# Output buffering of the squared-sum step in the node phase of a hand-synchronised GNN layer

A Trainium2 kernel in raw Bass, reviewed for correctness before it was run.

## The reference

~~~python
import numpy as np
import jax
import jax.numpy as jnp
def _softmax(x, axis=-1):
    return jax.nn.softmax(x, axis=axis)
def _gelu(x):
    return jax.nn.gelu(x, approximate=True)
def _silu(x):
    return jax.nn.silu(x)
def _sigmoid(x):
    return jax.nn.sigmoid(x)
def _layernorm(x, axis=-1, eps=1e-05):
    m = jnp.mean(x, axis=axis, keepdims=True)
    v = jnp.var(x, axis=axis, keepdims=True)
    return (x - m) / jnp.sqrt(v + eps)
def _scatter_add(tgt, idx, src, axis=0):
    return tgt.at[idx].add(src)
def _segment_sum(src, seg, n):
    return jax.ops.segment_sum(src, seg, n)
kernel_name = 'mk_gnn_resnorm_d1_gnn_r64_a62aba'
def setup_inputs(seed: int=0):
    np.random.seed(seed)
    _w = jnp.asarray
    def _rec_inputs():
        import jax
        import jax.numpy as jnp
        _gk = jax.random.key(seed)
        x = -0.0003713 + 1 * jax.random.normal(jax.random.fold_in(_gk, 1), (100000, 128), jnp.float32)
        src = jax.random.randint(jax.random.fold_in(_gk, 2), (50000,), 0, 100000, jnp.int32)
        dst = jnp.minimum((100000 * jax.random.uniform(jax.random.fold_in(_gk, 3), (50000,)) ** 2.0).astype(jnp.int32), 99999)
        _o = jnp.argsort(dst, stable=True)
        src = src[_o]
        dst = dst[_o]
        edge_attr_64 = 0.000155561 + 1.00019 * jax.random.normal(jax.random.fold_in(_gk, 11), (50000, 64), jnp.float32)
        return (x, src, dst, edge_attr_64)
    x, src, dst, edge_attr_64 = _rec_inputs()
    def _L0_gnn_setup():
        import jax, jax.numpy as jnp
        import numpy as np
        N, E, D, ED = (100000, 9375, 128, 64)
        RMS_EPS = 1.1920929e-07
        DEG_POWER = 0.5
        key = jax.random.key(seed)
        ks = jax.random.split(key, 12)
        s = 0.05
        return {'x': jax.random.normal(ks[0], (N, D), jnp.float32), 'edge_index': jax.random.randint(ks[1], (2, E), 0, N, jnp.int32), 'edge_attr': jax.random.normal(ks[2], (E, ED), jnp.float32), 'W1n': jax.random.normal(ks[3], (D, D), jnp.float32) * s, 'b1n': jnp.zeros((D,), jnp.float32), 'W2n': jax.random.normal(ks[4], (D, D), jnp.float32) * s, 'b2n': jnp.zeros((D,), jnp.float32), 'W1e': jax.random.normal(ks[5], (ED, D), jnp.float32) * s, 'b1e': jnp.zeros((D,), jnp.float32), 'W2e': jax.random.normal(ks[6], (D, D), jnp.float32) * s, 'b2e': jnp.zeros((D,), jnp.float32), 'gin_eps': jnp.float32(0.0), 'rms_w': jnp.ones((D,), jnp.float32)}
    _L0_gnn_all = _L0_gnn_setup()
    _L0_gnn_in = {k: v for k, v in _L0_gnn_all.items() if k in ('W1n', 'b1n', 'W2n', 'b2n', 'W1e', 'b1e', 'W2e', 'b2e', 'gin_eps', 'rms_w')}
    del _L0_gnn_all
    return {'x': x, 'src': src, 'dst': dst, 'edge_attr_64': edge_attr_64, 'L0_gnn_W1n': _L0_gnn_in['W1n'], 'L0_gnn_b1n': _L0_gnn_in['b1n'], 'L0_gnn_W2n': _L0_gnn_in['W2n'], 'L0_gnn_b2n': _L0_gnn_in['b2n'], 'L0_gnn_W1e': _L0_gnn_in['W1e'], 'L0_gnn_b1e': _L0_gnn_in['b1e'], 'L0_gnn_W2e': _L0_gnn_in['W2e'], 'L0_gnn_b2e': _L0_gnn_in['b2e'], 'L0_gnn_gin_eps': _L0_gnn_in['gin_eps'], 'L0_gnn_rms_w': _L0_gnn_in['rms_w']}
def reference(x, src, dst, edge_attr_64, L0_gnn_W1n, L0_gnn_b1n, L0_gnn_W2n, L0_gnn_b2n, L0_gnn_W1e, L0_gnn_b1e, L0_gnn_W2e, L0_gnn_b2e, L0_gnn_gin_eps, L0_gnn_rms_w):
    import jax
    import jax.numpy as jnp
    def _L0_gnn_ref(x, edge_index, edge_attr, W1n, b1n, W2n, b2n, W1e, b1e, W2e, b2e, gin_eps, rms_w):
        import jax, jax.numpy as jnp
        import numpy as np
        N, E, D, ED = (100000, 9375, 128, 64)
        RMS_EPS = 1.1920929e-07
        DEG_POWER = 0.5
        src, dst = (edge_index[0], edge_index[1])
        n = x.shape[0]
        deg = jnp.maximum(jnp.zeros((n,), x.dtype).at[dst].add(1.0), 1.0)
        edge_weight = (deg[src] * deg[dst]) ** (-DEG_POWER)
        edge_msg = jax.nn.relu(edge_attr @ W1e + b1e) @ W2e + b2e
        messages = (x[src] + edge_msg) * edge_weight[:, None]
        agg = jax.ops.segment_sum(messages, dst, num_segments=n)
        combined = (1.0 + gin_eps) * x + agg
        h = jax.nn.relu(combined @ W1n + b1n) @ W2n + b2n
        out = h + x
        out = out * jax.lax.rsqrt(jnp.mean(out * out, axis=-1, keepdims=True) + RMS_EPS) * rms_w
        return out
    edge_index = jnp.stack([src, dst])
    x = _layernorm(x + _L0_gnn_ref(x, edge_index, edge_attr_64, L0_gnn_W1n, L0_gnn_b1n, L0_gnn_W2n, L0_gnn_b2n, L0_gnn_W1e, L0_gnn_b1e, L0_gnn_W2e, L0_gnn_b2e, L0_gnn_gin_eps, L0_gnn_rms_w), axis=-1)
    return x
_drawn_inputs = setup_inputs
def setup_inputs(seed=0):
    import zlib
    import numpy as np
    out = dict(_drawn_inputs(seed))
    spreads = {'L0_gnn_b1n': (0.0, 0.413),
     'L0_gnn_b2n': (0.0, 0.1),
     'L0_gnn_b1e': (0.0, 2.0),
     'L0_gnn_b2e': (0.0, 2.0),
     'L0_gnn_rms_w': (1.0, 0.2)}
    factors = {'edge_attr_64': 6.833, 'L0_gnn_W1e': 6.826, 'L0_gnn_W2e': 5.415}
    for name, (base, spread) in spreads.items():
        noise = np.random.default_rng([zlib.crc32(name.encode()), seed]).standard_normal(out[name].shape)
        drawn = base * np.exp(spread * noise) if base else spread * noise
        out[name] = jnp.asarray(drawn.astype(out[name].dtype))
    for name, factor in factors.items():
        out[name] = (out[name] * factor).astype(out[name].dtype)
    return out
~~~

## The kernel before

This version failed with a data race:

~~~text
RaceCondition: Single-core race (core 0)
WRITE(junk) without proper synchronization with prior op WRITE(junk) which is Activation instruction #1023, but this WRITE is only synchronized with Activation instructions through #1019.
Prior Instruction I-943 : ACT Activation wait:S[res_ready]>=1 out=[dt.float32@junk_set:[[128, 128], [1, 128]], dt.float32@ssq_set:[[8, 128], [1, 1]]] in=[dt.float32@res_set:[[1024, 128], [1, 128]], 0, 1, 0] func=ActivationFunctionType.Square  update:S[ssq_ready]++1
Current Instruction I-944 : ACT Activation out=[dt.float32@junk_set:[[128, 128], [1, 128]], dt.float32@ssq_set+1:[[8, 128], [1, 1]]] in=[dt.float32@res_set+128:[[1024, 128], [1, 128]], 0, 1, 0] func=ActivationFunctionType.Square  update:S[ssq_ready]++1
~~~

~~~python
import concourse.bass as bass
from concourse import mybir
from contextlib import ExitStack
class Count:
    def __init__(self, i, per, base):
        self.i, self.per, self.base = i, per, base
    def __add__(self, k):
        return Count(self.i, self.per, self.base + k)
    def __sub__(self, k):
        return Count(self.i, self.per, self.base - k)
    def __mul__(self, k):
        return Count(self.i, self.per * k, self.base * k)
    def __floordiv__(self, k):
        assert self.per % k == 0
        return Count(self.i, self.per // k, self.base // k)
    def value(self):
        return self.i * self.per + self.base if self.base >= 0 else self.i * self.per - -self.base
def build(nc, x, src, dst, edge_attr, W1n, b1n, W2n, b2n, W1e, b1e, W2e, b2e, gin_eps, rms_w, out):
    f32 = mybir.dt.float32
    bf16 = mybir.dt.bfloat16
    f16 = mybir.dt.float16
    i32 = mybir.dt.int32
    ALU = mybir.AluOpType
    ACT = mybir.ActivationFunctionType
    P = 128
    N, D = x.shape
    E, ED = edge_attr.shape
    RMS_EPS = 1.1920929e-07
    LN_EPS = 1e-05
    TB = 4
    W = TB * P
    TILES = -(-E // P)
    BATCHES = -(-TILES // TB)
    BATCHES += BATCHES % 2
    FULL = E // P
    REST = E - FULL * P
    CH = TB
    assert BATCHES * TB <= CH * P and FULL // P == CH - 1
    NO_NODE = 2 * N
    SKIP = 1000000.0
    HIGH = -(-N // P)
    HIGH += HIGH % 2
    HCH = -(-HIGH // P)
    NPP = N // P
    NREM = N - NPP * P
    BN = 8
    BLOCKS = -(-(NPP + 1) // BN)
    LASTC = NPP - (BLOCKS - 1) * BN
    assert 0 < LASTC < BN
    STEPS = 2 * BLOCKS
    XR = 4
    agg_d = nc.dram_tensor("agg_scratch", (N, D), f32)
    tab_d = nc.dram_tensor("rsqrt_degree_scratch", (HCH * P * P, 1), f32)
    seg_d = nc.dram_tensor("segment_number_scratch", (CH * P * P,), bf16)
    agg_rows = agg_d[:, :]
    tab_rows = tab_d[:, :]
    with ExitStack() as ctx:
        def sb(name, shape, dt=f32):
            return ctx.enter_context(nc.sbuf_tensor(name, shape, dt))
        def sem(name):
            return ctx.enter_context(nc.semaphore(name))
        def sems(name, n):
            return [sem(f"{name}{i}") for i in range(n)]
        ident = sb("ident", [P, P])
        iota_i = sb("iota_i", [P, HIGH], i32)
        iota_h = sb("iota_h", [P, HIGH], f16)
        gidx_i = sb("gidx_i", [P, CH, P], i32)
        gidx = sb("gidx", [P, CH, P])
        ones = sb("ones", [P, P])
        ones_b = sb("ones_b", [P, P], bf16)
        zeros = sb("zeros", [P, 4096])
        w1e = sb("w1e", [ED, D])
        w2e = sb("w2e", [D, D])
        w1n = sb("w1n", [D, D])
        w2n = sb("w2n", [D, D])
        b1e_c = sb("b1e_c", [D, 1])
        b1n_c = sb("b1n_c", [D, 1])
        rms_b = sb("rms_b", [P, D])
        eps1 = sb("eps1", [P, 1])
        bias_f = sb("bias_f", [P, 2, D])
        bias_r = sb("bias_r", [P, 2, D])
        bias_s = sb("bias_s", [P, 2, D])
        bias_p = sb("bias_p", [P, 2, D], bf16)
        bias = sb("bias", [P, 2, TB, D], bf16)
        src_r = sb("src_r", [P, CH, P], i32)
        dst_r = sb("dst_r", [P, CH, P], i32)
        nxt_r = sb("nxt_r", [P, CH, P], i32)
        prv_r = sb("prv_r", [P, CH, P], i32)
        hi_r = sb("hi_r", [P, CH, P], i32)
        lo_r = sb("lo_r", [P, CH, P], i32)
        SRC, SCAT, SEG, RDEG, HI, LO = range(6)
        rows = [sb(f"rows{k}", [P, CH, P]) for k in range(6)]
        cols = [sb(f"cols{k}", [P, CH * P]) for k in range(6)]
        dst_f = sb("dst_f", [P, CH, P])
        nxt_f = sb("nxt_f", [P, CH, P])
        prv_f = sb("prv_f", [P, CH, P])
        new_f = sb("new_f", [P, CH, P])
        fst_f = sb("fst_f", [P, CH, P])
        seg_b = sb("seg_b", [P, CH, P], bf16)
        open_row = sb("open_row", [1, CH * P + 1])
        open_in = sb("open_in", [1, CH * P])
        open_col = sb("open_col", [P, CH])
        oh_hi = sb("oh_hi", [P, 2, TB, HIGH], f16)
        oh_lo = sb("oh_lo", [P, 2, TB, P], f16)
        cnt = sb("cnt", [P, HCH * P])
        tab = sb("tab", [P, HCH * P])
        gat_i = sb("gat_i", [P, 2, TB], i32)
        sca_i = sb("sca_i", [P, 2, TB], i32)
        rdg = sb("rdg", [P, 2, TB])
        ea = sb("ea", [P, 2, TB, ED])
        segq = sb("segq", [P, 2, W], bf16)
        xs = sb("xs", [P, 2, TB, D])
        ds = sb("ds", [P, 2, TB])
        eaT = sb("eaT", [ED, 2, W])
        he = sb("he", [P, 2, W])
        msg = sb("msg", [P, 2, TB, D])
        same = sb("same", [P, 2, TB, P])
        carry = sb("carry", [P, 2, TB, P])
        sums = sb("sums", [P, 2, D])
        scaled = sb("scaled", [P, 2, TB, D])
        xn = sb("xn", [P, XR, BN, D])
        ag = sb("ag", [P, XR, BN, D])
        on = sb("on", [P, 2, BN, D])
        comb = sb("comb", [P, 2, TB, D])
        cT = sb("cT", [P, 2, W])
        hn = sb("hn", [P, 2, W])
        res = sb("res", [P, 2, TB, D])
        rw = sb("rw", [P, 2, TB, D])
        yn = sb("yn", [P, 2, TB, D])
        junk = sb("junk", [P, D])
        ssq = sb("ssq", [P, 2, TB])
        rin = sb("rin", [P, 2, TB])
        rrt = sb("rrt", [P, 2, TB])
        st6 = sb("st6", [P, 2, TB, 6])
        mv = sb("mv", [P, 2, TB, 2])
        vin = sb("vin", [P, 2, TB])
        vrt = sb("vrt", [P, 2, TB])
        ps = [ctx.enter_context(nc.psum_tensor(f"bank{i}", [P, 512], f32)) for i in range(8)]
        zero_set = sem("zero_set")
        consts = sem("consts")
        ident_s = sem("ident_s")
        pads_set = sem("pads_set")
        rows_in = sem("rows_in")
        wts_in = sem("wts_in")
        agg_zeroed = sem("agg_zeroed")
        dchain = sem("dchain")
        achain = sem("achain")
        pchain = sem("pchain")
        lasts_ready = sem("lasts_ready")
        lasts_turned = sem("lasts_turned")
        open_scanned = sem("open_scanned")
        open_turned = sem("open_turned")
        len_ready = sem("len_ready")
        rdeg_ready = sem("rdeg_ready")
        rows_ready = sem("rows_ready")
        cols_turned = sem("cols_turned")
        cols_ready = sem("cols_ready")
        seg_out = sem("seg_out")
        onehot = sem("onehot")
        counted = sem("counted")
        cnt_ready = sem("cnt_ready")
        cnt_turned = sem("cnt_turned")
        tab_inv = sem("tab_inv")
        tab_ready = sem("tab_ready")
        tab_out = sem("tab_out")
        ea_in = sems("ea_in", 2)
        segq_in = sems("segq_in", 2)
        xs_in = sems("xs_in", 2)
        ds_in = sems("ds_in", 2)
        scattered = sems("scattered", 2)
        gidx_ready = sem("gidx_ready")
        sidx_ready = sem("sidx_ready")
        eaT_done = sem("eaT_done")
        eaT_ready = sem("eaT_ready")
        h_done = sem("h_done")
        h_ready = sem("h_ready")
        m_done = sem("m_done")
        msg_ready = sem("msg_ready")
        masks_ready = sem("masks_ready")
        tile_summed = sem("tile_summed")
        sums_ready = sem("sums_ready")
        scaled_ready = sem("scaled_ready")
        xn_in = sems("xn_in", XR)
        ag_in = sems("ag_in", XR)
        out_sent = sems("out_sent", 2)
        xe_ready = sem("xe_ready")
        comb_ready = sem("comb_ready")
        cT_done = sem("cT_done")
        cT_ready = sem("cT_ready")
        hn_done = sem("hn_done")
        hn_ready = sem("hn_ready")
        o_done = sem("o_done")
        res_ready = sem("res_ready")
        rw_ready = sem("rw_ready")
        ssq_ready = sem("ssq_ready")
        rin_ready = sem("rin_ready")
        rrt_ready = sem("rrt_ready")
        y_ready = sem("y_ready")
        vin_ready = sem("vin_ready")
        vrt_ready = sem("vrt_ready")
        fin_ready = sem("fin_ready")
        sp_passed = sem("sp_passed")
        pool_passed = sem("pool_passed")
        dve_passed = sem("dve_passed")
        pe_passed = sem("pe_passed")
        dve_a = sem("dve_a")
        dve_b = sem("dve_b")
        dve_c = sem("dve_c")
        dve_d = sem("dve_d")
        block = ctx.enter_context(nc.Block())
        def at(n):
            return n.value() if isinstance(n, Count) else n
        def need(eng, s, value):
            if not (isinstance(value, int) and value <= 0):
                eng.wait_ge(s, at(value))
        def apart(eng, passed):
            eng.sem_inc(passed, 1)
        def run(eng, total, unroll, step, tail=0, head=1, peel=0):
            rounds = total // unroll - peel
            for n in range(head * unroll):
                step(n, n % unroll)
            with eng.Fori(head, rounds) as i:
                for u in range(unroll):
                    step(Count(i, unroll, u), u)
            for n in range(rounds * unroll, total + tail):
                step(n, n % unroll)
        def live(n, total):
            return not isinstance(n, int) or 0 <= n < total
        def block_loads(B):
            return (B // XR + 1 + (isinstance(B, int) and B == BLOCKS - 1)) * 16
        ZERO_COLS = 32
        ZERO_DMAS = -(-NPP // ZERO_COLS) + 1
        ROW_DMAS = 13
        def index_rows(eng, tile, a, off):
            lo = 1 if off < 0 else 0
            n = 0
            if off < 0:
                eng.dma_start(tile[0:1, 0, 1:P], a[0:P - 1].rearrange("(o c) -> o c", o=1)).then_inc(rows_in, 16)
                eng.dma_start(tile[1:P, 0, :], a[P + off:P * P + off].rearrange("(p c) -> p c", c=P)).then_inc(rows_in, 16)
                n += 2
            span = P * P * (CH - 1)
            eng.dma_start(tile[:, lo:CH - 1, :],
                          a[lo * P * P + off:span + off].rearrange("(k p c) -> p k c", p=P, c=P)).then_inc(rows_in, 16)
            more = FULL - P * (CH - 1)
            eng.dma_start(tile[0:more, CH - 1, :],
                          a[span + off:FULL * P + off].rearrange("(p c) -> p c", c=P)).then_inc(rows_in, 16)
            eng.dma_start(tile[more:more + 1, CH - 1, 0:REST - off],
                          a[FULL * P + off:E].rearrange("(o c) -> o c", o=1)).then_inc(rows_in, 16)
            return n + 3
        x_main = x[0:NPP * P, :].rearrange("(p i) d -> p i d", p=P)
        ag_main = agg_d[0:NPP * P, :].rearrange("(p i) d -> p i d", p=P)
        out_main = out[0:NPP * P, :].rearrange("(p i) d -> p i d", p=P)
        @block.sync
        def _(sp):
            sp.wait_ge(pads_set, 4)
            sent = 0
            for tile, a, off in ((dst_r, dst, 0), (nxt_r, dst, 1), (prv_r, dst, -1), (src_r, src, 0)):
                sent += index_rows(sp, tile, a, off)
            assert 16 * sent == 16 * (ROW_DMAS + 1)
            for o, i in ((w1e[:, :], W1e), (w2e[:, :], W2e), (w1n[:, :], W1n), (w2n[:, :], W2n),
                         (b1e_c[:, :], b1e.rearrange("(p o) -> p o", o=1)),
                         (b1n_c[:, :], b1n.rearrange("(p o) -> p o", o=1)),
                         (rms_b[:, :], rms_w.rearrange("(o d) -> o d", o=1).partition_broadcast(P)),
                         (eps1[:, :], gin_eps.rearrange("(o d) -> o d", o=1).partition_broadcast(P)),
                         (bias_f[:, 0, :], b2e.rearrange("(o d) -> o d", o=1).partition_broadcast(P)),
                         (bias_f[:, 1, :], b2n.rearrange("(o d) -> o d", o=1).partition_broadcast(P))):
                sp.dma_start(o, i).then_inc(wts_in, 16)
            sp.wait_ge(rows_ready, 1)
            sp.dma_start(seg_d[:].rearrange("(k p c) -> p k c", p=P, c=P), seg_b[:, :, :]).then_inc(seg_out, 16)
            sp.wait_ge(seg_out, 16)
            def edge_loads(b, u):
                s = u % 2
                need(sp, eaT_done, b - 1)
                apart(sp, sp_passed)
                if isinstance(b, int) and b * W + W > E:
                    whole = FULL - b * TB
                    sp.dma_start(ea[:, s, 0:whole, :],
                                 edge_attr[b * W:FULL * P, :].rearrange("(j p) d -> p j d", p=P)).then_inc(ea_in[s], 16)
                    sp.dma_start(ea[0:REST, s, whole, :], edge_attr[FULL * P:E, :]).then_inc(ea_in[s], 16)
                else:
                    sp.dma_start(ea[:, s, :, :],
                                 edge_attr[bass.ds(at(b * W), W), :].rearrange("(j p) d -> p j d", p=P)).then_inc(ea_in[s], 16)
                need(sp, masks_ready, b - 1)
                apart(sp, sp_passed)
                sp.dma_start(segq[:, s, :],
                             seg_d[bass.ds(at(b * W), W)].rearrange("(o c) -> o c", o=1).partition_broadcast(P)
                             ).then_inc(segq_in[s], 16)
            run(sp, BATCHES, 2, edge_loads, peel=1)
            for s in range(2):
                sp.wait_ge(scattered[s], 16 * TB * (BATCHES // 2))
            def node_block(B, u):
                s = u % XR
                if live(B - 5, BLOCKS):
                    o = (u - 5) % 2
                    need(sp, fin_ready, (B - 5) * 2 + 2)
                    if isinstance(B, int) and B - 5 == BLOCKS - 1:
                        sp.dma_start(out_main[:, (B - 5) * BN:NPP, :], on[:, o, 0:LASTC, :]).then_inc(out_sent[o], 16)
                        sp.dma_start(out[NPP * P:N, :], on[0:NREM, o, LASTC, :]).then_inc(out_sent[o], 16)
                    else:
                        sp.dma_start(out_main[:, bass.ds(at((B - 5) * BN), BN), :], on[:, o, :, :]).then_inc(out_sent[o], 16)
                if live(B, BLOCKS):
                    need(sp, y_ready, B * 2 - (2 * XR - 2))
                    need(sp, comb_ready, B * 2 - (2 * XR - 2))
                    for t, d, view, s_in in ((xn, x, x_main, xn_in), (ag, agg_d, ag_main, ag_in)):
                        if isinstance(B, int) and B == BLOCKS - 1:
                            sp.dma_start(t[:, s, 0:LASTC, :], view[:, B * BN:NPP, :]).then_inc(s_in[s], 16)
                            sp.dma_start(t[0:NREM, s, LASTC, :], d[NPP * P:N, :]).then_inc(s_in[s], 16)
                        else:
                            sp.dma_start(t[:, s, :, :], view[:, bass.ds(at(B * BN), BN), :]).then_inc(s_in[s], 16)
            run(sp, BLOCKS, XR, node_block, tail=5, head=2)
            for o in range(2):
                blocks = len(range(o, BLOCKS, 2))
                sp.wait_ge(out_sent[o], 16 * (blocks + int((BLOCKS - 1) % 2 == o)))
        @block.gpsimd
        def _(pool):
            pool.memset(zeros[:, :], 0.0).then_inc(zero_set, 1)
            for t, v in ((dst_r, NO_NODE), (nxt_r, NO_NODE), (prv_r, NO_NODE), (src_r, 0)):
                pool.memset(t[:, :, :], v).then_inc(pads_set, 1)
            pool.memset(ident[:, :], 0.0).then_inc(pchain, 1)
            pool.wait_ge(pchain, 1)
            pool.affine_select(out=ident[:, :], in_=ident[:, :], compare_op=ALU.not_equal, fill=1.0, base=0,
                               pattern=[[-1, P]], channel_multiplier=1).then_inc(ident_s, 1)
            pool.iota(iota_i[:, :], pattern=[[1, HIGH]], base=0, channel_multiplier=0).then_inc(consts, 1)
            pool.iota(gidx_i[:, :, :], pattern=[[P * P, CH], [1, P]], base=0, channel_multiplier=P).then_inc(consts, 1)
            pool.memset(ones[:, :], 1.0).then_inc(consts, 1)
            pool.memset(ones_b[:, :], 1.0).then_inc(consts, 1)
            pool.memset(cnt[:, :], 0.0).then_inc(consts, 1)
            pool.memset(ea[:, :, :, :], 0.0).then_inc(consts, 1)
            def gathers(b, u):
                s = u % 2
                if live(b, BATCHES):
                    pool.wait_ge(gidx_ready, at(b + 1))
                    need(pool, msg_ready, b - 1)
                    apart(pool, pool_passed)
                    for j in range(TB):
                        pool.indirect_dma_start(out=xs[:, s, j, :], out_offset=None, in_=x,
                                                in_offset=bass.IndirectOffsetOnAxis(ap=gat_i[:, s, j:j + 1], axis=0)
                                                ).then_inc(xs_in[s], 16)
                    if isinstance(b, int) and b == 0:
                        pool.wait_ge(tab_out, 16)
                    need(pool, masks_ready, b - 1)
                    apart(pool, pool_passed)
                    for j in range(TB):
                        pool.indirect_dma_start(out=ds[:, s, j:j + 1], out_offset=None, in_=tab_rows,
                                                in_offset=bass.IndirectOffsetOnAxis(ap=gat_i[:, s, j:j + 1], axis=0)
                                                ).then_inc(ds_in[s], 16)
                c = b - 2
                if live(c, BATCHES):
                    if isinstance(c, int) and c == 0:
                        pool.wait_ge(agg_zeroed, ZERO_DMAS * 16)
                    pool.wait_ge(sidx_ready, at(c + 1))
                    for j in range(TB):
                        pool.wait_ge(scaled_ready, at(c * TB + j + 1))
                        apart(pool, pool_passed)
                        pool.indirect_dma_start(out=agg_rows,
                                                out_offset=bass.IndirectOffsetOnAxis(ap=sca_i[:, s, j:j + 1], axis=0),
                                                in_=scaled[:, s, j, :], in_offset=None,
                                                bounds_check=N - 1, oob_is_err=False).then_inc(scattered[s], 16)
            run(pool, BATCHES, 2, gathers, tail=2)
            def node_step(n, u):
                if live(n, STEPS):
                    s, xsl, h = u % 2, (u // 2) % XR, (u % 2) * TB
                    B = (n) // 2
                    loads = block_loads(B)
                    pool.wait_ge(xn_in[xsl], at(loads))
                    pool.wait_ge(ag_in[xsl], at(loads))
                    need(pool, cT_done, n - 1)
                    apart(pool, pool_passed)
                    pool.tensor_scalar(comb[:, s, :, :], xn[:, xsl, h:h + TB, :], eps1[:, 0:1], None,
                                       ALU.mult).then_inc(xe_ready, 1)
                    pool.wait_ge(xe_ready, at(n + 1))
                    pool.tensor_tensor(comb[:, s, :, :], comb[:, s, :, :], ag[:, xsl, h:h + TB, :],
                                       ALU.add).then_inc(comb_ready, 1)
                m, s = n - 3, (u - 3) % 2
                if live(m, STEPS):
                    pool.wait_ge(res_ready, at(m + 1))
                    need(pool, y_ready, m - 1)
                    pool.tensor_tensor(rw[:, s, :, :], res[:, s, :, :],
                                       rms_b[:, :].unsqueeze(1).to_broadcast([P, TB, D]), ALU.mult).then_inc(rw_ready, 1)
            run(pool, STEPS, 2 * XR, node_step, tail=3)
        @block.scalar
        def _(act):
            act.wait_ge(zero_set, 1)
            for c in range(0, NPP, ZERO_COLS):
                w = min(ZERO_COLS, NPP - c)
                act.dma_start(ag_main[:, c:c + w, :],
                              zeros[:, 0:w * D].rearrange("p (i d) -> p i d", d=D)).then_inc(agg_zeroed, 16)
            act.dma_start(agg_d[NPP * P:N, :], zeros[0:NREM, 0:D]).then_inc(agg_zeroed, 16)
            act.wait_ge(len_ready, 1)
            act.activation(rows[RDEG][:, :, :], rows[RDEG][:, :, :], ACT.Sqrt).then_inc(rdeg_ready, 1)
            for k in range(6):
                act.wait_ge(cols_turned, k + 1)
                act.activation(cols[k][:, :], ps[4 + k % 2][:, :], ACT.Copy).then_inc(cols_ready, 1)
            act.wait_ge(tab_inv, 1)
            act.activation(tab[:, :], tab[:, :], ACT.Sqrt).then_inc(tab_ready, 1)
            act.wait_ge(tab_ready, 1)
            act.dma_start(tab_d[:, :].rearrange("(c p l) o -> p c (l o)", p=P, l=P),
                          tab[:, :].rearrange("p (c l) -> p c l", l=P)).then_inc(tab_out, 16)
            def tile_out(b, u, j):
                s = u % 2
                t = b * TB + j
                act.wait_ge(tile_summed, at(t + 1))
                act.activation(sums[:, j % 2, :], ps[6 + j % 2][:, 0:D], ACT.Copy).then_inc(sums_ready, 1)
                if j == 0:
                    act.wait_ge(sidx_ready, at(b + 1))
                    need(act, scattered[s], b // 2 * 16 * TB)
                act.activation(scaled[:, s, j, :], ps[6 + j % 2][:, 0:D], ACT.Copy,
                               scale=rdg[:, s, j:j + 1]).then_inc(scaled_ready, 1)
            def edge_step(b, u):
                s = u % 2
                if live(b, BATCHES):
                    act.wait_ge(eaT_done, at(b + 1))
                    need(act, h_done, b - 1)
                    act.activation(eaT[:, s, :], ps[2][0:ED, :], ACT.Copy).then_inc(eaT_ready, 1)
                if live(b - 1, BATCHES):
                    tile_out(b - 1, u - 1, 0)
                if live(b, BATCHES):
                    act.wait_ge(h_done, at(b + 1))
                    need(act, m_done, b - 1)
                    act.activation(he[:, s, :], ps[3][:, :], ACT.Relu, bias=b1e_c[:, 0:1]).then_inc(h_ready, 1)
                if live(b - 1, BATCHES):
                    for j in range(1, TB):
                        tile_out(b - 1, u - 1, j)
            act.wait_ge(wts_in, 160)
            run(act, BATCHES, 2, edge_step, tail=1)
            def node_step(n, u):
                s = u % 2
                if live(n, STEPS):
                    act.wait_ge(cT_done, at(n + 1))
                    need(act, hn_done, n - 1)
                    act.activation(cT[:, s, :], ps[s][:, :], ACT.Copy).then_inc(cT_ready, 1)
                m, s = n - 1, (u - 1) % 2
                if live(m, STEPS):
                    act.wait_ge(hn_done, at(m + 1))
                    need(act, o_done, m - 1)
                    act.activation(hn[:, s, :], ps[2 + s][:, :], ACT.Relu, bias=b1n_c[:, 0:1]).then_inc(hn_ready, 1)
                m, s = n - 3, (u - 3) % 2
                if live(m, STEPS):
                    act.wait_ge(res_ready, at(m + 1))
                    need(act, rin_ready, m - 1)
                    for j in range(TB):
                        act.activation(junk[:, :], res[:, s, j, :], ACT.Square,
                                       accum_out=ssq[:, s, j:j + 1]).then_inc(ssq_ready, 1)
                m, s = n - 4, (u - 4) % 2
                if live(m, STEPS):
                    act.wait_ge(rin_ready, at(m + 1))
                    need(act, y_ready, m - 1)
                    act.activation(rrt[:, s, :], rin[:, s, :], ACT.Sqrt).then_inc(rrt_ready, 1)
                m, s = n - 5, (u - 5) % 2
                if live(m, STEPS):
                    act.wait_ge(vin_ready, at(m + 1))
                    need(act, fin_ready, m - 1)
                    act.activation(vrt[:, s, :], vin[:, s, :], ACT.Sqrt).then_inc(vrt_ready, 1)
            run(act, STEPS, 2 * XR, node_step, tail=6)
        @block.vector
        def _(dve):
            done = [0]
            def link(ins):
                done[0] += 1
                ins.then_inc(dchain, 1)
                dve.wait_ge(dchain, done[0])
            dve.wait_ge(consts, 6)
            dve.tensor_copy(iota_h[:, :], iota_i[:, :])
            link(dve.tensor_copy(gidx[:, :, :], gidx_i[:, :, :]))
            dve.wait_ge(rows_in, 16 * (ROW_DMAS + 1))
            dve.tensor_copy(dst_f[:, :, :], dst_r[:, :, :])
            dve.tensor_copy(nxt_f[:, :, :], nxt_r[:, :, :])
            dve.tensor_scalar(hi_r[:, :, :], dst_r[:, :, :], 7, None, ALU.arith_shift_right)
            dve.tensor_scalar(lo_r[:, :, :], dst_r[:, :, :], P - 1, None, ALU.bitwise_and)
            dve.tensor_copy(rows[SRC][:, :, :], src_r[:, :, :])
            link(dve.tensor_copy(prv_f[:, :, :], prv_r[:, :, :]))
            dve.tensor_copy(rows[HI][:, :, :], hi_r[:, :, :])
            dve.tensor_copy(rows[LO][:, :, :], lo_r[:, :, :])
            dve.tensor_tensor(nxt_f[:, :, :], dst_f[:, :, :], nxt_f[:, :, :], ALU.is_equal)
            link(dve.tensor_tensor(new_f[:, :, :], dst_f[:, :, :], prv_f[:, :, :], ALU.not_equal))
            dve.scalar_tensor_tensor(rows[SCAT][:, :, :], nxt_f[:, :, :], SKIP, dst_f[:, :, :], ALU.mult, ALU.add)
            link(dve.scalar_tensor_tensor(fst_f[:, :, :], gidx[:, :, :], 1.0, new_f[:, :, :], ALU.add, ALU.mult))
            for k in range(CH):
                dve.tensor_tensor_scan(rows[SEG][:, k, :], ones[:, :], new_f[:, k, :], 0.0, ALU.mult, ALU.add)
                last = dve.tensor_tensor_scan(prv_f[:, k, :], ones[:, :], fst_f[:, k, :], 0.0, ALU.mult, ALU.max)
            link(last)
            last = dve.tensor_copy(seg_b[:, :, :], rows[SEG][:, :, :])
            dve.tensor_copy(open_col[:, :], prv_f[:, :, P - 1]).then_inc(lasts_ready, 1)
            link(last)
            dve.memset(open_row[:, 0:1], 0.0)
            dve.wait_ge(lasts_turned, 1)
            link(dve.tensor_copy(open_in[:, :], ps[4][0:1, :]))
            link(dve.tensor_tensor_scan(open_row[:, 1:CH * P + 1], open_in[:, :], open_in[:, :], 0.0,
                                        ALU.max, ALU.max))
            dve.sem_inc(open_scanned, 1)
            dve.wait_ge(open_turned, 1)
            link(dve.tensor_copy(open_col[:, :], ps[5][:, 0:CH]))
            for k in range(CH):
                last = dve.tensor_scalar(fst_f[:, k, :], prv_f[:, k, :], open_col[:, k:k + 1], None, ALU.max)
            link(last)
            link(dve.scalar_tensor_tensor(new_f[:, :, :], fst_f[:, :, :], -1.0, gidx[:, :, :], ALU.mult, ALU.add))
            link(dve.tensor_scalar(new_f[:, :, :], new_f[:, :, :], 2.0, None, ALU.add))
            dve.reciprocal(rows[RDEG][:, :, :], new_f[:, :, :]).then_inc(len_ready, 1)
            dve.sem_inc(rows_ready, 1)
            dve.wait_ge(wts_in, 160)
            link(dve.tensor_scalar(eps1[:, :], eps1[:, :], 1.0, None, ALU.add))
            dve.wait_ge(ident_s, 1)
            for k in range(3):
                link(dve.tensor_copy(bias_p[:, :, :], bias_f[:, :, :]))
                link(dve.tensor_copy(bias_r[:, :, :], bias_p[:, :, :]))
                if k == 0:
                    link(dve.tensor_scalar(bias_s[:, :, :], bias_r[:, :, :], ident[:, k:k + 1], None, ALU.mult))
                else:
                    link(dve.scalar_tensor_tensor(bias_s[:, :, :], bias_r[:, :, :], ident[:, k:k + 1],
                                                  bias_s[:, :, :], ALU.mult, ALU.add))
                link(dve.tensor_tensor(bias_f[:, :, :], bias_f[:, :, :], bias_r[:, :, :], ALU.subtract))
            for j in range(TB):
                last = dve.tensor_copy(bias[:, :, j, :], bias_s[:, :, :])
            link(last)
            dve.wait_ge(cols_ready, 6)
            def count_step(b, u):
                s = u % 2
                need(dve, counted, b - 1)
                for j in range(TB):
                    dve.tensor_scalar(oh_hi[:, s, j, :], iota_h[:, :], cols[HI][:, bass.ds(at(b * TB + j), 1)], None,
                                      ALU.is_equal)
                    dve.tensor_scalar(oh_lo[:, s, j, :], iota_h[:, 0:P], cols[LO][:, bass.ds(at(b * TB + j), 1)], None,
                                      ALU.is_equal).then_inc(onehot, 1)
            run(dve, BATCHES, 2, count_step)
            dve.wait_ge(counted, BATCHES)
            dve.tensor_copy(cnt[:, 0:512], ps[0][:, :])
            dve.tensor_copy(cnt[:, 512:HIGH], ps[1][:, 0:HIGH - 512]).then_inc(cnt_ready, 1)
            dve.wait_ge(cnt_turned, 1)
            dve.tensor_scalar(tab[:, 0:512], ps[4][:, :], 1.0, None, ALU.max)
            link(dve.tensor_scalar(tab[:, 512:HCH * P], ps[5][:, 0:HCH * P - 512], 1.0, None, ALU.max))
            dve.reciprocal(tab[:, :], tab[:, :]).then_inc(tab_inv, 1)
            def gather_indices(b, u):
                dve.tensor_copy(gat_i[:, u % 2, :], cols[SRC][:, bass.ds(at(b * TB), TB)]).then_inc(gidx_ready, 1)
            def edge_step(b, u):
                s = u % 2
                if live(b + 1, BATCHES):
                    need(dve, xs_in[1 - s], (b + 1) // 2 * 16 * TB)
                    need(dve, ds_in[1 - s], (b + 1) // 2 * 16 * TB)
                    gather_indices(b + 1, u + 1)
                need(dve, scattered[s], b // 2 * 16 * TB)
                dve.tensor_copy(sca_i[:, s, :], cols[SCAT][:, bass.ds(at(b * TB), TB)])
                dve.tensor_copy(rdg[:, s, :], cols[RDEG][:, bass.ds(at(b * TB), TB)]).then_inc(sidx_ready, 1)
                dve.wait_ge(segq_in[s], at((b // 2 + 1) * 16))
                need(dve, tile_summed, (b - 1) * TB)
                dve.tensor_scalar(carry[:, s, :, :].rearrange("p j c -> p (j c)"), segq[:, s, :], 0.0,
                                  ident[:, P - 1:P], ALU.is_equal, ALU.mult)
                dve.wait_ge(ds_in[s], at((b // 2 + 1) * 16 * TB))
                for j in range(TB):
                    last = dve.tensor_scalar(same[:, s, j, :], segq[:, s, j * P:(j + 1) * P],
                                             cols[SEG][:, bass.ds(at(b * TB + j), 1)], ds[:, s, j:j + 1],
                                             ALU.is_equal, ALU.mult)
                last.then_inc(masks_ready, 1)
                dve.wait_ge(xs_in[s], at((b // 2 + 1) * 16 * TB))
                dve.wait_ge(m_done, at(b + 1))
                dve.tensor_tensor(msg[:, s, :, :].rearrange("p j d -> p (j d)"), ps[4 + s][:, :],
                                  xs[:, s, :, :].rearrange("p j d -> p (j d)"), ALU.add).then_inc(msg_ready, 1)
            gather_indices(0, 0)
            run(dve, BATCHES, 2, edge_step, peel=1)
            def node_step(n, u):
                m, s = n - 4, (u - 4) % 2
                if live(m, STEPS):
                    dve.wait_ge(ssq_ready, at(m * TB + TB))
                    need(dve, rrt_ready, m - 1)
                    dve.tensor_scalar(rin[:, s, :], ssq[:, s, :], 1.0 / D, RMS_EPS, ALU.mult, ALU.add
                                      ).then_inc(dve_a, 1)
                    dve.wait_ge(dve_a, at(m + 1))
                    dve.reciprocal(rin[:, s, :], rin[:, s, :]).then_inc(rin_ready, 1)
                m, s = n - 2, (u - 2) % 2
                if live(m, STEPS):
                    xsl, h = ((u - 2) // 2) % XR, ((u - 2) % 2) * TB
                    dve.wait_ge(o_done, at(m + 1))
                    need(dve, ssq_ready, (m - 1) * TB)
                    need(dve, rw_ready, m - 1)
                    dve.tensor_tensor(res[:, s, :, :].rearrange("p j d -> p (j d)"), ps[4 + s][:, :],
                                      xn[:, xsl, h:h + TB, :].rearrange("p j d -> p (j d)"),
                                      ALU.add).then_inc(res_ready, 1)
                m, s = n - 5, (u - 5) % 2
                if live(m, STEPS):
                    xsl, h = ((u - 5) // 2) % XR, ((u - 5) % 2) * TB
                    dve.wait_ge(rrt_ready, at(m + 1))
                    dve.wait_ge(rw_ready, at(m + 1))
                    for j in range(TB):
                        last = dve.scalar_tensor_tensor(yn[:, s, j, :], rw[:, s, j, :], rrt[:, s, j:j + 1],
                                                        xn[:, xsl, h + j, :], ALU.mult, ALU.add)
                    last.then_inc(y_ready, 1)
                    dve.wait_ge(y_ready, at(m + 1))
                    for j in range(TB):
                        last = dve.bn_stats(st6[:, s, j, :], yn[:, s, j, :])
                    last.then_inc(dve_b, 1)
                    dve.wait_ge(dve_b, at(m + 1))
                    apart(dve, dve_passed)
                    for j in range(TB):
                        last = dve.bn_aggr(mv[:, s, j, :], st6[:, s, j, :])
                    last.then_inc(dve_c, 1)
                    dve.wait_ge(dve_c, at(m + 1))
                    need(dve, vrt_ready, m - 1)
                    dve.tensor_scalar(vin[:, s, :], mv[:, s, :, 1], LN_EPS, None, ALU.add).then_inc(dve_d, 1)
                    dve.wait_ge(dve_d, at(m + 1))
                    dve.reciprocal(vin[:, s, :], vin[:, s, :]).then_inc(vin_ready, 1)
                m, s = n - 6, (u - 6) % 2
                if live(m, STEPS):
                    B = (m) // 2
                    o, h = ((u - 6) // 2) % 2, ((u - 6) % 2) * TB
                    dve.wait_ge(vrt_ready, at(m + 1))
                    if (u - 6) % 2 == 0:
                        need(dve, out_sent[o], B // 2 * 16)
                    for j in range(TB):
                        last = dve.tensor_scalar(on[:, o, h + j, :], yn[:, s, j, :], mv[:, s, j, 0:1],
                                                 vrt[:, s, j:j + 1], ALU.subtract, ALU.mult)
                    last.then_inc(fin_ready, 1)
            run(dve, STEPS, 2 * XR, node_step, tail=6)
        @block.tensor
        def _(pe):
            pe.wait_ge(ident_s, 1)
            pe.wait_ge(consts, 6)
            pe.wait_ge(lasts_ready, 1)
            for k in range(CH):
                last = pe.transpose(ps[4][0:1, k * P:(k + 1) * P], open_col[:, k:k + 1], ident[:, :])
            last.then_inc(lasts_turned, 1)
            pe.wait_ge(open_scanned, 1)
            for k in range(CH):
                last = pe.transpose(ps[5][:, k:k + 1], open_row[0:1, k * P:(k + 1) * P], ident[0:1, 0:1])
            last.then_inc(open_turned, 1)
            pe.wait_ge(rows_ready, 1)
            pe.wait_ge(rdeg_ready, 1)
            for k in range(6):
                need(pe, cols_ready, k - 1)
                for c in range(CH):
                    last = pe.transpose(ps[4 + k % 2][:, c * P:(c + 1) * P], rows[k][:, c, :], ident[:, :])
                last.then_inc(cols_turned, 1)
            def count_step(b, u):
                s = u % 2
                for j in range(TB):
                    pe.wait_ge(onehot, at(b * TB + j + 1))
                    first = isinstance(b, int) and b == 0 and j == 0
                    end = isinstance(b, int) and b == BATCHES - 1 and j == TB - 1
                    pe.matmul(ps[0][:, :], oh_lo[:, s, j, :], oh_hi[:, s, j, 0:512], start=first, stop=end)
                    last = pe.matmul(ps[1][:, 0:HIGH - 512], oh_lo[:, s, j, :], oh_hi[:, s, j, 512:HIGH],
                                     start=first, stop=end)
                last.then_inc(counted, 1)
            run(pe, BATCHES, 2, count_step, peel=1)
            pe.wait_ge(cnt_ready, 1)
            pe.wait_ge(cols_ready, 6)
            for c in range(HCH):
                last = pe.transpose(ps[4 + c // 4][:, (c % 4) * P:(c % 4 + 1) * P], cnt[:, c * P:(c + 1) * P],
                                    ident[:, :])
            last.then_inc(cnt_turned, 1)
            pe.wait_ge(wts_in, 160)
            pe.wait_ge(tab_inv, 1)
            def tile_sum(b, u, j):
                s = u % 2
                t = b * TB + j
                if j == 0:
                    pe.wait_ge(msg_ready, at(b + 1))
                    pe.wait_ge(masks_ready, at(b + 1))
                need(pe, scaled_ready, t - 1)
                first = isinstance(t, int) and t == 0
                last = pe.matmul(ps[6 + j % 2][:, 0:D], same[:, s, j, :], msg[:, s, j, :], start=True, stop=first)
                if not first:
                    pe.wait_ge(sums_ready, at(t))
                    last = pe.matmul(ps[6 + j % 2][:, 0:D], carry[:, s, j, :], sums[:, (j - 1) % 2, :],
                                     start=False, stop=True)
                last.then_inc(tile_summed, 1)
            def edge_step(b, u):
                s = u % 2
                if live(b, BATCHES):
                    loads = (b // 2 + 1) * 16 + (16 if isinstance(b, int) and b * W + W > E else 0)
                    pe.wait_ge(ea_in[s], at(loads))
                    need(pe, eaT_ready, b)
                    apart(pe, pe_passed)
                    for j in range(TB):
                        last = pe.transpose(ps[2][0:ED, j * P:(j + 1) * P], ea[:, s, j, :], ident[:, :])
                    last.then_inc(eaT_done, 1)
                if live(b - 1, BATCHES):
                    tile_sum(b - 1, u - 1, 0)
                if live(b, BATCHES):
                    pe.wait_ge(eaT_ready, at(b + 1))
                    need(pe, h_ready, b)
                    pe.matmul(ps[3][:, :], w1e[:, :], eaT[:, s, :], start=True, stop=True).then_inc(h_done, 1)
                if live(b - 1, BATCHES):
                    tile_sum(b - 1, u - 1, 1)
                if live(b, BATCHES):
                    need(pe, msg_ready, b - 1)
                    pe.matmul(ps[4 + s][:, :], ones_b[:, :], bias[:, 0, :, :].rearrange("p j d -> p (j d)"),
                              start=True, stop=False)
                    pe.wait_ge(h_ready, at(b + 1))
                    for j in range(TB):
                        last = pe.matmul(ps[4 + s][:, j * P:(j + 1) * P], he[:, s, j * P:(j + 1) * P], w2e[:, :],
                                         start=False, stop=j == TB - 1)
                    last.then_inc(m_done, 1)
                if live(b - 1, BATCHES):
                    tile_sum(b - 1, u - 1, 2)
                    tile_sum(b - 1, u - 1, 3)
            run(pe, BATCHES, 2, edge_step, tail=1, peel=1)
            def node_step(n, u):
                s = u % 2
                if live(n, STEPS):
                    pe.wait_ge(comb_ready, at(n + 1))
                    need(pe, cT_ready, n - 1)
                    for j in range(TB):
                        last = pe.transpose(ps[s][:, j * P:(j + 1) * P], comb[:, s, j, :], ident[:, :])
                    last.then_inc(cT_done, 1)
                m, s = n - 1, (u - 1) % 2
                if live(m, STEPS):
                    pe.wait_ge(cT_ready, at(m + 1))
                    need(pe, hn_ready, m - 1)
                    pe.matmul(ps[2 + s][:, :], w1n[:, :], cT[:, s, :], start=True, stop=True).then_inc(hn_done, 1)
                m, s = n - 2, (u - 2) % 2
                if live(m, STEPS):
                    need(pe, res_ready, m - 1)
                    pe.matmul(ps[4 + s][:, :], ones_b[:, :], bias[:, 1, :, :].rearrange("p j d -> p (j d)"),
                              start=True, stop=False)
                    pe.wait_ge(hn_ready, at(m + 1))
                    for j in range(TB):
                        last = pe.matmul(ps[4 + s][:, j * P:(j + 1) * P], hn[:, s, j * P:(j + 1) * P], w2n[:, :],
                                         start=False, stop=j == TB - 1)
                    last.then_inc(o_done, 1)
            run(pe, STEPS, 2 * XR, node_step, tail=2)
_INS = ['x', 'src', 'dst', 'edge_attr_64', 'L0_gnn_W1n', 'L0_gnn_b1n', 'L0_gnn_W2n', 'L0_gnn_b2n', 'L0_gnn_W1e',
        'L0_gnn_b1e', 'L0_gnn_W2e', 'L0_gnn_b2e', 'L0_gnn_gin_eps', 'L0_gnn_rms_w']
def kernel(**inputs):
    import numpy as _np
    import concourse.bacc as _bacc
    from concourse import mybir as _mybir
    from concourse.bass_utils import run_bass_kernel_spmd as _run
    nc = _bacc.Bacc("TRN2", target_bir_lowering=False, num_devices=1)
    arrays, args = {}, []
    for name in _INS:
        a = _np.asarray(inputs[name])
        a = _np.ascontiguousarray(a.reshape(a.shape or (1,)))
        arrays[f"in_{name}"] = a
        args.append(nc.dram_tensor(f"in_{name}", a.shape, _mybir.dt.from_np(a.dtype), kind="ExternalInput").ap())
    out = nc.dram_tensor("out_0", arrays["in_x"].shape, _mybir.dt.float32, kind="ExternalOutput").ap()
    build(nc, *args, out)
    r = _run(nc, [arrays], core_ids=[0])
    return r.results[0]["out_0"]
~~~

## The change

The ScalarE computes each row's sum of squares with a `Square` activation whose useful result is `accum_out`. Its elementwise output is a by-product that all four calls of a step used to write to one shared tile. The change gives that output its own place per step parity and per sub-tile, `squares[:, s, j, :]`, so back-to-back activations no longer touch the same bytes. Reuse two steps later relies on the existing wait on `rin_ready`.

~~~diff
--- before.py
+++ after.py
@@ -126,9 +126,9 @@
         hn = sb("hn", [P, 2, W])
         res = sb("res", [P, 2, TB, D])
         rw = sb("rw", [P, 2, TB, D])
         yn = sb("yn", [P, 2, TB, D])
-        junk = sb("junk", [P, D])
+        squares = sb("squares", [P, 2, TB, D])
         ssq = sb("ssq", [P, 2, TB])
         rin = sb("rin", [P, 2, TB])
         rrt = sb("rrt", [P, 2, TB])
         st6 = sb("st6", [P, 2, TB, 6])
@@ -438,9 +438,9 @@
                 if live(m, STEPS):
                     act.wait_ge(res_ready, at(m + 1))
                     need(act, rin_ready, m - 1)
                     for j in range(TB):
-                        act.activation(junk[:, :], res[:, s, j, :], ACT.Square,
+                        act.activation(squares[:, s, j, :], res[:, s, j, :], ACT.Square,
                                        accum_out=ssq[:, s, j:j + 1]).then_inc(ssq_ready, 1)
                 m, s = n - 4, (u - 4) % 2
                 if live(m, STEPS):
                     act.wait_ge(rin_ready, at(m + 1))
~~~

## The check

The check is the build for the chip, then a run in the instruction-level simulator with its race detector on. The run must end, and the outputs must be finite and agree with the reference within bounds. The ways it can end:

A. it passes
B. a data race: two accesses to the same memory (SBUF, PSUM or DRAM) that nothing orders, a PSUM bank conflict among them
C. a semaphore race: a wait that different increments can meet, or an increment or clear that is not ordered with a wait and can change what the wait sees
D. deadlock or hang: instructions wait on each other for ever, whether the build finds the cycle, the simulator stops, or the run times out
E. NaN or inf turns up in an output or on the way
F. wrong values: finite, but they differ from the reference by more than the check allows
G. a read of memory that was never written or still holds another tile's data, or an access out of bounds
H. the build refuses the kernel: no space, an operand or instruction that the hardware rules do not allow, or a check of the builder such as low-precision accumulation
I. the chip stops the program with an error

## The review, before the run

**The repaired write.** Within a step the four calls write disjoint `squares[:, s, j, :]` and disjoint `ssq[:, s, j:j + 1]`. Slot `s` returns at step m, after step m-2.
- ACT first executes `need(act, rin_ready, m - 1)`, which implies `rin` of step m-2 finished.
- DVE issued that `rin` only after `dve.wait_ge(ssq_ready, at(m * TB + TB))`, so all four squares of m-2 were complete.
- Steps 0 and 1 use fresh slots. Nothing reads `squares`.

**Space.** Summing every `sb(...)` gives 212,596 bytes per partition, up 3,584 from 209,012. The Trainium skill's SBUF page leaves about 208 KiB (212,992) after the descriptor scratch. Rounding each tensor to 32 bytes adds 140, giving 212,736. It fits with at most 256 bytes left. Coarser rounding or a few hidden constants could break it.

**Rest of the node phase.** The earlier run stopped at the second `Square`, so the later steps have not been exercised.
- `res`: rewritten after `need(dve, ssq_ready, (m - 1) * TB)` and `need(dve, rw_ready, m - 1)`. Safe.
- `rin`, `rrt`, `vin`, `vrt`: guarded by `rrt_ready`, `y_ready`, `vrt_ready` and `fin_ready`, each at m-1. Safe.
- `comb`, `cT`, `hn`, `rw`: guarded by `cT_done`, `hn_done`, `o_done` and `y_ready`. Safe.
- PSUM: `ps[s]`, `ps[2+s]` and `ps[4+s]` wait on `cT_ready`, `hn_ready` and `res_ready` at m-1. The edge phase's last readers are covered by PE's waits on `msg_ready`, `eaT_ready` and `h_ready`. Safe.
- `xn`, `ag`: block B reuses the slot of B-4, whose last step is 2B-7. SP waits for `y_ready` and `comb_ready` at 2B-6. Exact.
- `on`: `out_sent[o]` at `B // 2 * 16` counts exactly the earlier blocks of that parity. Final counts are 49·16 and 50·16, since block 97 sends two DMAs.
- `xn_in`, `ag_in`: block 97 (slot 1) needs 26·16, which `block_loads` gives in the static tail.
- `Count` arithmetic: floor division with negative bases checks out. At u=0, `B // 2` becomes 2i-2.
- Deadlock: each engine's step n needs only step n-1 or earlier work elsewhere, or parts of step n issued before their consumer. No cycle.

**Least trusted place: `yn` on DVE.** y(m) overwrites the slot that on(m-2) read on the same engine one loop step earlier. No explicit `fin_ready` wait protects it.
- In steady state, `dve.wait_ge(dve_a, at(m + 1))` at the top of the step closes it, because that increment follows on(m-2).
- At n=200 the `rin` block is dead (m=196). y(195) waits only for `rrt_ready` and `rw_ready` at 196.
- Both can be met before on(193), issued at n=199, completes. DVE's latest knowledge of itself is `dve_d` of n=199, before on(193).
- This is a write after a read on one in-order engine. The Trainium skill's VectorE page documents same-engine read-after-write as unsafe and says nothing of this direction.
- The detector did flag a same-engine write-after-write. If it treats reads as strictly, this tail step is a race. The actual stream order preserves the values.

`mv` and `st6` do not share this hole, because the waits on `y_ready` and `dve_b` intervene.

**Numerics.** Degree table, segment sums with carry from partition 127, three-part bf16 bias, RMS scaling and layernorm match the reference algebra. One-hot counts and segment numbers are exact in f16 and bf16. Stale columns 6 and 7 of the last block hold finite data and are never stored.

The changed line is properly ordered, and all other reuse has a wait. The tail read-then-write on `yn` and the thin SBUF margin remain as doubts.

A 0.48, B 0.32, C 0.02, D 0.02, E 0.01, F 0.05, G 0.01, H 0.08, I 0.01

Forecast: A.

## The result

The version failed with a data race.

~~~text
RaceCondition: Single-core race (core 0)
WRITE(yn) without proper synchronization with prior op READ(yn) which is DVE instruction #5814, but this WRITE is only synchronized with DVE instructions through #5812.
Prior Instruction I-2436 : DVE TensorScalarPtr wait:S[vrt_ready]>=194 out=[dt.float32@on_set+512:[[2048, 128], [1, 128]]] in=[dt.float32@yn_set+512:[[1024, 128], [1, 128]], dt.float32@mv_set+8:[[16, 128], [1, 1]], dt.float32@vrt_set+4:[[8, 128], [1, 1]]] op0=AluOpType.subtract reverse0=False op1=AluOpType.mult reverse1=False apply_transpose=False is_tensor_scalar_addr=False is_scalar_tensor_tensor=False is_tensor_tensor_scan=False negate_second_output=False 
Current Instruction I-2442 : DVE TensorScalarPtr wait:S[rw_ready]>=196 out=[dt.float32@yn_set+512:[[1024, 128], [1, 128]]] in=[dt.float32@rw_set+512:[[1024, 128], [1, 128]], dt.float32@rrt_set+4:[[8, 128], [1, 1]], dt.float32@xn_set+1536:[[4096, 128], [1, 128]]] op0=AluOpType.mult reverse0=False op1=AluOpType.add reverse1=False apply_transpose=False is_tensor_scalar_addr=False is_scalar_tensor_tensor=True is_tensor_tensor_scan=False negate_second_output=False 
~~~

## The repair

A later version passed the same check. Against the failing version:

~~~diff
--- before.py
+++ after.py
@@ -579,6 +579,7 @@
                     xsl, h = ((u - 5) // 2) % XR, ((u - 5) % 2) * TB
                     dve.wait_ge(rrt_ready, at(m + 1))
                     dve.wait_ge(rw_ready, at(m + 1))
+                    need(dve, fin_ready, m - 1)
                     for j in range(TB):
                         last = dve.scalar_tensor_tensor(yn[:, s, j, :], rw[:, s, j, :], rrt[:, s, j:j + 1],
                                                         xn[:, xsl, h + j, :], ALU.mult, ALU.add)
~~~

## Why

The fault is a same-engine write after read on `yn`. It lies in the DVE's node phase, in lines the change did not touch.

`yn` has two slots. `on(m-2)`, the `dve.tensor_scalar(on[:, o, h + j, :], yn[:, s, j, :], ...)` loop, reads slot s. `y(m)`, the `scalar_tensor_tensor(yn[:, s, j, :], ...)` loop, overwrites the same slot. Both run on the DVE, `on(m-2)` at the end of step n = m+4 and `y(m)` in step n = m+5. Before the repair, the `y` block waits only for `rrt_ready` and `rw_ready`, and neither says that `on(m-2)` has completed.

In most steps another block supplies the order. The `rin` block stands first in `node_step` and does `dve.wait_ge(dve_a, at(m + 1))`. The instruction behind that increment was issued after `on` of the previous step, so the wait covers those reads.

The counts show where this ends:
- NPP = 781, BLOCKS = 98 and STEPS = 196. The loop covers n up to 191, and with `tail=6` static steps run on to n = 201.
- At n = 199 the `rin` block has m = 195 and is live.
- At n = 200 it has m = 196 and is dead, so there is no `dve_a` wait. The `res` block (m = 198) is dead too.
- The `y` block at n = 200 has m = 195, which is live and is the last `y`.

The message fits these counts:
- The prior read waits for `S[vrt_ready]>=194`, so it is `on(193)`, issued at n = 199. Its operand `yn_set+512` is slot 1, j = 0.
- The current write waits for `S[rw_ready]>=196`, so it is `y(195)`. With u = 0, s = (0-5)%2 = 1, again `yn_set+512`. `xn_set+1536` gives xsl = 1, h = 4, which also matches.
- At n = 199, the block of `y(194)` reaches the `vin` add, which the DVE awaits through `dve_d`. Next come the reciprocal, which it does not await, and then `on(193)` with j = 0. That is the gap in the message: synchronised "through #5812" against a read at #5814.

Of the reuses of `yn`, only this last `y` is unprotected. The first reuse, m = 2 at n = 7, has a live `rin` block.

The repair is the single line `need(dve, fin_ready, m - 1)`. `fin_ready` rises by one after the last `on` instruction of each step. At m = 195 the line waits for 194, which is the increment of `on(193)`. For m = 1 the value is 0, so no wait is emitted; for m = 2 it is 1, the increment of `on(0)`. `on(m-2)` is issued before `y(m)` in DVE order, so the wait names only earlier work and adds no cycle. The later version passed. The line is a real completion wait on the reader, so it supplies the missing order. In the steady state it names reads that the `dve_a` wait already covers.

The `squares` lines have nothing to do with this failure. They removed the `junk` race: the earlier run stopped at the `Square` calls behind `res_ready>=1`, and this one got past them to the tail. The `yn` hole was already present in that version, where an earlier stop hid it.

The evidence does not settle whether a wait in the tail step alone would have been enough (not run).

## On a chip

Nothing shown measures it. The Trainium skill's VectorE page documents stale data for a same-engine read after write and is silent on this write-after-read direction. In the code three more `on` instructions stand between the first read of the slot and the write that was reported, so damage on a chip seems unlikely, but that is inference.

## The review in hindsight

The review found the exact fault: the buffer, the step n = 200, the dead `rin` block, and "DVE's latest knowledge of itself is `dve_d` of n=199, before on(193)". The message confirms that sentence to the instruction. It still chose A.

The wrong step was the weighing: "This is a write after a read on one in-order engine", followed by "If it treats reads as strictly, this tail step is a race." It left open that the detector might excuse a read on an in-order engine, and with A at 0.48 against B at 0.32 it leaned that way. The earlier message pointed the other way. It objected to two Activation instructions in program order on one engine, and it counted synchronisation only up to the last instruction whose completion that engine's waits had established. Program order alone had just been shown not to count between two writes.

The closing words "all other reuse has a wait" are too broad as written, since `yn` at n = 200 has none that covers the earlier reads; the sentence after them does list that reuse as a doubt. The remark that stream order "preserves the values" concerns the result, and the check judges ordering as well.

The analysis of the changed line and of the other node buffers agrees with the later version's pass. That `mv` and `st6` escape follows from the code; no run tests it for `mv` at n = 200, since the failing run stopped before that write and the repair's wait also covers it.

## What to carry to other kernels

When a reused buffer is protected only by a wait that belongs to another pipeline stage, check the drain steps, where that stage may be dead while the write still happens. Under this race detector, program order on one engine, here the Activation engine and the DVE, did not order a write against an earlier write or an earlier read. On these engines, check that each such pair has a wait which implies that the earlier access has completed or an explicit drain between the two, or has separate bytes. After a first race is fixed, go through the code beyond it as if new, since the earlier run never reached it.
